# A change to a kernel

A Trainium2 kernel in Tile. Each change is traced through the code before it is run; then its result is given, and at the end why.

## The inputs

From the reference program:

~~~python
kernel_name = 'mk_sandwich_d1_jaxref_r4_06d1b7'
~~~

The reference program's inputs, by name, type and shape:

~~~text
L0_attn_x: float32 [8, 512, 256]
L0_attn_in_proj_w: float32 [1024, 256]
L0_attn_conv_w: float32 [512, 1, 4]
L0_attn_conv_b: float32 [512]
L0_attn_x_proj_w: float32 [33, 512]
L0_attn_dt_proj_w: float32 [512, 1]
L0_attn_dt_proj_b: float32 [512]
L0_attn_A_log: float32 [512, 16]
L0_attn_D: float32 [512]
L0_attn_out_proj_w: float32 [256, 512]
L0_ffn_Wq: float32 [16, 256, 64]
L0_ffn_Wk: float32 [16, 256, 64]
L0_ffn_Wv: float32 [16, 8, 256, 64]
L0_ffn_Wo: float32 [16, 8, 64, 256]
L0_ffn_Wsel_v: float32 [16, 8, 256]
L0_ffn_Wsel_o: float32 [16, 8, 256]
L0_ffn_ln1_g: float32 [256]
L0_ffn_ln1_b: float32 [256]
L0_ffn_ln2_g: float32 [256]
L0_ffn_ln2_b: float32 [256]
L0_ffn_W1: float32 [256, 1024]
L0_ffn_b1: float32 [1024]
L0_ffn_W2: float32 [1024, 256]
L0_ffn_b2: float32 [256]
~~~

## The kernel

This version passes the check below. Lines that stand in the diff are not repeated here, as marked.

~~~python
# ... lines 1 to 3 stand in the diff
from concourse import mybir
from concourse._compat import with_exitstack
from concourse.masks import make_identity
F32 = mybir.dt.float32
AF = mybir.ActivationFunctionType
ALU = mybir.AluOpType
AX = mybir.AxisListType
PSUM = bass.MemoryType.PSUM
P = 128
B, S, D = 8, 512, 256
ND = D // P
NT = S // P
DI, NS, KC = 512, 16, 4
NC = DI // P
NG = 2
H, HP, E, F = 16, 64, 8, 1024
NF = F // P
NROT, BASE = 32, 10000.0
EPS = 1e-5
# ... lines 23 to 28 stand in the diff
    def __init__(self, nc, const, pool):
        self.nc, self.pool = nc, pool
        self.power = const.tile([P, NT], F32, name="minus_half")
        nc.gpsimd.memset(self.power, -0.5)
    def __call__(self, out, rows):
        nc, n = self.nc, len(rows)
        st = self.pool.tile([P, n, 6], F32, tag="ln_st", name="ln_st")
        mv = self.pool.tile([P, n, 2], F32, tag="ln_mv", name="ln_mv")
        rs = self.pool.tile([P, n], F32, tag="ln_rs", name="ln_rs")
# ... lines 38 to 49 stand in the diff
    tc: tile.TileContext,
    x: bass.AP,
    m_in: bass.AP,
    m_chan: bass.AP,
    m_x: bass.AP,
    m_dt: bass.AP,
    m_out: bass.AP,
    wqk: bass.AP,
    wv: bass.AP,
    wo: bass.AP,
    wsel: bass.AP,
    w1: bass.AP,
    b1: bass.AP,
    w2: bass.AP,
    rows: bass.AP,
    rope: bass.AP,
    turn: bass.AP,
    out: bass.AP,
):
    nc = tc.nc
    const = ctx.enter_context(tc.tile_pool(name="const", bufs=1))
    small = ctx.enter_context(tc.tile_pool(name="small", bufs=4))
    ident = const.tile([P, P], F32, name="ident")
    make_identity(nc, ident)
    norm = _Norm(nc, const, small)
    args = (x, m_in, m_chan, m_x, m_dt, m_out, wqk, wv, wo, wsel, w1, b1, w2, rows, rope, turn)
    _layers(tc, ident, norm, *args, out)
def _layers(
    tc, ident, norm, x, m_in, m_chan, m_x, m_dt, m_out, wqk, wv, wo, wsel, w1, b1, w2, rows, rope,
    turn, out,
):
    nc = tc.nc
    with ExitStack() as ctx:
        pool = lambda name, bufs, **kw: ctx.enter_context(tc.tile_pool(name=name, bufs=bufs, **kw))
        const = pool("const1", 1)
        wpool = pool("weights", 2)
        seq = pool("seq", 2)
        big = pool("big", 6)
        half = pool("half", 5)
        work = pool("work", 2)
        one = pool("one", 1)
        step = pool("step", 2)
        small = pool("small1", 4)
        psum = pool("psum", 3, space=PSUM)
        psum_a = pool("psum_a", 1, space=PSUM)
        x1_d = [tc.dram_tile([P, NT, D], F32, name=f"x1_d_{b}") for b in range(B)]
        go_d = [tc.dram_tile([H * E, S], F32, name=f"go_d_{b}") for b in range(B)]
        bc_d = [tc.dram_tile([2 * NS + 1, S], F32, name=f"bc_d_{b}") for b in range(B)]
        wqk_d = [tc.dram_tile([P, 2, ND, P], F32, name=f"wqk_d_{i}") for i in range(H // 2)]
        chan = const.tile([P, NC, NCH], F32, name="chan")
        nc.sync.dma_start(out=chan, in_=m_chan)
        w_x = const.tile([P, NC, 2 * NS + 1], F32, name="w_x")
        nc.sync.dma_start(out=w_x, in_=m_x)
        w_dt = const.tile([P, NC], F32, name="w_dt")
        nc.sync.dma_start(out=w_dt, in_=m_dt.rearrange("o (m p) -> p (o m)", p=P))
        decay = const.tile([P, NC, NS], F32, name="decay")
        nc.scalar.activation(decay, chan[:, :, AL : AL + NS], AF.Exp)
        nc.vector.tensor_scalar(decay, decay, -1.0, None, ALU.mult)
        w_sel = const.tile([P, ND, 2 * H * E], F32, name="w_sel")
        nc.sync.dma_start(out=w_sel, in_=wsel)
        angle = const.tile([P, 2, 1, S], F32, name="angle")
        nc.sync.dma_start(out=angle[:, :, 0, :], in_=rope)
        half_turn = const.tile([P, P], F32, name="half_turn")
        nc.sync.dma_start(out=half_turn, in_=turn)
        b1_t = const.tile([P, NF], F32, name="b1_t")
        nc.sync.dma_start(out=b1_t, in_=b1)
        rows_t = const.tile([P, 5, D], F32, name="rows_t")
        nc.sync.dma_start(
            out=rows_t.rearrange("p r d -> p (r d)"), in_=rows.to_broadcast([P, 5 * D])
        )
        g1, o1, g2, o2, b2_t = (rows_t[:, i : i + 1, :].to_broadcast([P, NT, D]) for i in range(5))
        order = const.tile([P, E], F32, name="order")
        for e in range(E):
            nc.gpsimd.memset(order[:, e : e + 1], float(E - e))
        def scale_queries():
            for i in range(H // 2):
                w = wpool.tile([P, 2, ND, P], F32, tag="wqk", name=f"wqk_s_{i}")
                nc.sync.dma_start(out=w, in_=wqk[i])
                nc.vector.tensor_scalar(w[:, 0], w[:, 0], HP**-0.5, None, ALU.mult)
                nc.sync.dma_start(out=wqk_d[i], in_=w)
        def banks(name):
            return psum.tile([P, 2, S], F32, tag="mm", name=name)
        def to_features(to, frm, name):
            ps = banks(f"ps_tr_{name}")
            for c in range(ND):
# ... lines 135 to 150 stand in the diff
                ps = banks(f"ps_in_{b}_{m}")
                for i in range(2):
                    for c in range(ND):
                        nc.tensor.matmul(
# ... lines 155 to 187 stand in the diff
            row = half.tile([P, S], F32, tag="half", name=f"row_{b}")
# ... lines 189 to 282 stand in the diff
            for t in range(NT):
                for c in range(ND):
                    nc.tensor.matmul(
# ... lines 286 to 295 stand in the diff
            for g, to in ((0, gv), (1, gt)):
# ... lines 297 to 339 stand in the diff
                ps = banks(f"ps_qk_{self.id}")
                for i in range(2):
                    for c in range(ND):
                        nc.tensor.matmul(
# ... lines 344 to 359 stand in the diff
                    self.pt = one.tile([P, 2, NT, S], F32, tag="pt", name=f"pt_{self.id}")
                ps = banks(f"ps_s_{self.id}_{t}")
                for j in range(2):
                    feats = slice(j * HP, j * HP + HP)
                    nc.tensor.matmul(
# ... lines 365 to 384 stand in the diff
                    for i in range(NT):
# ... lines 386 to 391 stand in the diff
            def values(self, k):
                if k == 0:
                    self.v = one.tile([P, 2, NT, HP], F32, tag="v", name=f"v_{self.id}")
                j, t = k // 2, k % 2 * 2
                if t == 0:
                    self.wv = wpool.tile([P, ND, E * HP], F32, tag="wv", name=f"wv_{self.id}_{j}")
                    nc.sync.dma_start(out=self.wv, in_=wv[2 * self.pair + j])
                ps = banks(f"ps_v_{self.id}_{k}")
                for i in range(2):
                    for c in range(ND):
                        nc.tensor.matmul(
# ... lines 403 to 408 stand in the diff
                    ve, ps.rearrange("p a (e i) -> p a e i", i=HP),
                    gate.unsqueeze(3).to_broadcast([P, 2, E, HP]), ALU.mult,
                )
                nc.gpsimd.tensor_tensor(ve[:, :, 0:4], ve[:, :, 0:4], ve[:, :, 4:8], ALU.add)
                nc.gpsimd.tensor_tensor(ve[:, :, 0:2], ve[:, :, 0:2], ve[:, :, 2:4], ALU.add)
                nc.gpsimd.tensor_tensor(
                    self.v[:, j, t : t + 2, :], ve[:, :, 0], ve[:, :, 1], ALU.add
                )
            def attend(self):
                po = banks(f"ps_o_{self.id}")
                for t in range(NT):
                    for j in range(2):
                        nc.tensor.matmul(
# ... lines 422 to 485 stand in the diff
                        at = k * NF // 2 + f + i
                        for c in range(ND):
                            nc.tensor.matmul(
# ... lines 489 to 573 stand in the diff
    ang = inv[:, None] * np.arange(S, dtype=np.float32)[None, :]
    cos, sin = np.ones((HP, S), np.float32), np.zeros((HP, S), np.float32)
    cos[:NROT] = np.tile(np.cos(ang), (2, 1))
    sin[:NROT] = np.tile(np.sin(ang), (2, 1))
    rope = np.stack([np.tile(cos, (2, 1)), np.tile(sin, (2, 1))], 1)
    turn = np.zeros((P, P), np.float32)
    for h in range(2):
        for i in range(half):
            a, b = h * HP + i, h * HP + half + i
            turn[b, a] = -1.0
            turn[a, b] = 1.0
    return rope, turn
def _laid_out(np, v):
    v = {k: np.asarray(a) for k, a in v.items()}
    m = {k[len("L0_attn_"):]: a for k, a in v.items() if k.startswith("L0_attn_")}
    f = {k[len("L0_ffn_"):]: a for k, a in v.items() if k.startswith("L0_ffn_")}
    def blocks(a):
        return np.moveaxis(a.reshape(-1, P, *a.shape[1:]), 0, 1)
    chan = np.concatenate(
        [m["conv_w"][:, 0, :]] + [m[k][:, None] for k in ("conv_b", "dt_proj_b", "D")] + [m["A_log"]], 1
    )
    x_rows = np.concatenate([m["x_proj_w"][1:], m["x_proj_w"][:1]], 0)
    qk = np.stack([f["Wq"], f["Wk"]], 0).reshape(2, H // 2, 2, ND, P, HP)
    qk = qk.transpose(1, 4, 0, 3, 2, 5).reshape(H // 2, P, 2, ND, P)
    wv = f["Wv"].reshape(H, E, ND, P, HP).transpose(0, 3, 2, 1, 4).reshape(H, P, ND, E * HP)
    wo = f["Wo"].reshape(H, E // 2, P, D).transpose(0, 2, 1, 3)
    sel = np.stack([f["Wsel_v"], f["Wsel_o"]], 0).reshape(2 * H * E, D)
    rope, turn = _constants(np)
    return {
        "x": m["x"],
        "m_in": blocks(m["in_proj_w"].T),
        "m_chan": blocks(chan),
        "m_x": blocks(x_rows.T),
        "m_dt": m["dt_proj_w"].reshape(1, DI),
        "m_out": blocks(m["out_proj_w"].T),
        "wqk": qk,
        "wv": wv,
        "wo": wo,
        "wsel": blocks(sel.T),
        "w1": blocks(f["W1"]),
        "b1": blocks(f["b1"]),
        "w2": blocks(f["W2"]),
        "rows": np.concatenate([f[k] for k in ("ln1_g", "ln1_b", "ln2_g", "ln2_b", "b2")])[None],
        "rope": rope,
        "turn": turn,
    }
def kernel(**inputs):
    import numpy as np
    import concourse.bacc as bacc
    from concourse.bass_utils import run_bass_kernel_spmd
    nc = bacc.Bacc("TRN2", target_bir_lowering=False, num_devices=1)
    arrays, args = {}, []
    for name, a in _laid_out(np, inputs).items():
        a = np.ascontiguousarray(a)
        arrays[f"in_{name}_dram"] = a
        dt = mybir.dt.from_np(a.dtype)
        args.append(nc.dram_tensor(f"in_{name}_dram", a.shape, dt, kind="ExternalInput").ap())
    args.append(nc.dram_tensor("out_dram", (B, S, D), F32, kind="ExternalOutput").ap())
    with tile.TileContext(nc) as tc:
        kernel_body(tc, *args)
    r = run_bass_kernel_spmd(nc, [arrays], core_ids=[0])
    return r.results[0]["out_dram"]
~~~

## The check

Each version is built for the chip and then run in the instruction-level simulator with its race detector on. The run must end, and the outputs must be finite and agree with the reference within bounds. A version can fail by a data race, a semaphore race, a deadlock, NaN or inf, wrong values, a read of memory that it has not written, or a refusal by the build. The simulator fills memory that was never written with NaN and refuses most reads of bytes that still belong to an earlier tile. Tile gives a tile its slot at its first write; tiles of one tag take their slots in the order in which the code first writes them, while other ready work may be reordered; a deadlock over slots is found when the kernel is built. The race detector takes semaphore waits and drains, with what follows from them, as order. Queue order serves between TensorE's matmuls and transposes, except in the row-tile case below; on another engine it does not order a compute instruction's write after an earlier compute instruction's read, whatever the distance. It also counts as data races, when nothing orders them, two engines on one PSUM bank and 32-partition quadrant, reads included; two matmuls from different row tiles of one tiling mode into one bank and quadrant; and two Pool instructions in which different Q7 cores both read or both write the same 16 partitions, the cores being counted from each operand's start partition. A wait on an engine's compute instruction covers its earlier compute instructions. Most reads of SBUF or PSUM bytes last written under another tensor's name are refused, padding included.

## Change 1, to the kernel above

~~~diff
--- before.py
+++ after.py
@@ -1,3 +1,4 @@
+import heapq
 from contextlib import ExitStack
 import concourse.bass as bass
 import concourse.tile as tile
@@ -23,6 +24,8 @@
 X0 = 6.5
 S0 = 0.99849881774
 FAR = 1e30
+STEP = 9.6
+MANUAL = {mybir.EngineType.PE, mybir.EngineType.DVE, mybir.EngineType.Activation, mybir.EngineType.Pool}
 CW, CB, DTB, DD, AL = 0, 4, 5, 6, 7
 NCH = AL + NS
 class _Norm:
@@ -38,12 +41,34 @@
         for i, r in enumerate(rows):
             nc.vector.bn_stats(st[:, i, :], r)
             nc.vector.bn_aggr(mv[:, i, :], st[:, i, :])
+            yield 0.7
         nc.vector.tensor_scalar(rs, mv[:, :, 1], EPS, None, ALU.add)
         nc.gpsimd.tensor_tensor(rs, rs, self.power[:, :n], ALU.pow)
+        yield 2.2
         for i, r in enumerate(rows):
             nc.vector.tensor_scalar(
                 out[:, i, :], r, mv[:, i, 0:1], rs[:, i : i + 1], ALU.subtract, ALU.mult
             )
+            yield 0.7
+class _Order:
+    def __init__(self):
+        self.now, self.n, self.queue = 0.0, 0, []
+    def pe(self, us):
+        self.now += us
+    def after(self, us, do):
+        heapq.heappush(self.queue, (self.now + us, self.n, do))
+        self.n += 1
+    def start(self, parts, us=0.0):
+        def go():
+            wait = next(parts, None)
+            if wait is not None:
+                self.after(wait, go)
+        self.after(us, go)
+    def run(self, until=None):
+        while self.queue and (self.queue[0][0] <= self.now if until is None else not until()):
+            at, _, do = heapq.heappop(self.queue)
+            self.now = max(self.now, at)
+            do()
 @with_exitstack
 def kernel_body(
     ctx: ExitStack,
@@ -135,16 +160,23 @@
                 for t in range(NT):
                     nc.tensor.transpose(ps[:, c, bass.ts(t, P)], frm[:, t, bass.ts(c, P)], ident)
             nc.scalar.copy(to, ps)
+        das = [const.tile([P, NG, S], F32, name=f"da_{i}") for i in range(2)]
+        for da in das:
+            nc.gpsimd.memset(da[:, :, 0:1], 0.0)
         n = NT * 2 * H
         state = {}
+        order_of = _Order()
+        pe, after = order_of.pe, order_of.after
         def mamba(b):
             xin = big.tile([P, NT, D], F32, tag="big", name=f"xin_{b}")
             nc.sync.dma_start(out=xin, in_=x[b].rearrange("(t p) d -> p t d", p=P))
             xn = big.tile([P, NT, D], F32, tag="big", name=f"xn_m_{b}")
-            norm(xn, [xin[:, t, :] for t in range(NT)])
-            yield
+            yield 0.1
+            yield from norm(xn, [xin[:, t, :] for t in range(NT)])
             xt = one.tile([P, ND, S], F32, tag="xt_m", name=f"xt_m_{b}")
             to_features(xt, xn, f"m_{b}")
+            pe(1.05)
+            yield 1.5
             def project(m):
                 w = wpool.tile([P, ND, 2 * P], F32, tag="w_m", name=f"w_in_{b}_{m}")
                 nc.sync.dma_start(out=w, in_=m_in[:, :, m * P : (m + 2) * P])
@@ -155,33 +187,37 @@
                             ps[:, i, :], lhsT=w[:, c, bass.ts(i, P)], rhs=xt[:, c, :],
                             start=(c == 0), stop=(c == ND - 1),
                         )
+                pe(3.42)
                 return ps
             xc = one.tile([P, NC, S], F32, tag="xc", name=f"xc_{b}")
+            raw = []
             for m in range(0, NC, 2):
-                yield
                 ps = project(m)
-                for i in range(2):
-                    tap = lambda k: chan[:, m + i, CW + k : CW + k + 1]
-                    to = xc[:, m + i, :]
-                    nc.vector.tensor_scalar(
-                        to, ps[:, i, :], tap(KC - 1), chan[:, m + i, CB : CB + 1], ALU.mult, ALU.add
-                    )
-                    for k in range(KC - 1):
-                        late = KC - 1 - k
-                        nc.vector.scalar_tensor_tensor(
-                            to[:, late:], ps[:, i, : S - late], tap(k), to[:, late:],
-                            ALU.mult, ALU.add,
-                        )
+                raw.append(big.tile([P, 2, S], F32, tag="big", name=f"raw_{b}_{m}"))
+                nc.scalar.copy(raw[-1], ps)
+                yield 1.5
+            for m in range(NC):
+                src, to = raw[m // 2][:, m % 2, :], xc[:, m, :]
+                tap = lambda k: chan[:, m, CW + k : CW + k + 1]
+                nc.vector.tensor_scalar(
+                    to, src, tap(KC - 1), chan[:, m, CB : CB + 1], ALU.mult, ALU.add
+                )
+                for k in range(KC - 1):
+                    yield 0.8
+                    late = KC - 1 - k
+                    nc.vector.scalar_tensor_tensor(
+                        to[:, late:], src[:, : S - late], tap(k), to[:, late:], ALU.mult, ALU.add
+                    )
+                yield 0.8
             nc.scalar.activation(xc, xc, AF.Silu)
-            yield
-            yield
-            yield
+            yield 4.0
             px = banks(f"ps_x_{b}")
             for m in range(NC):
                 nc.tensor.matmul(
                     px[: 2 * NS + 1, 0, :], lhsT=w_x[:, m, :], rhs=xc[:, m, :],
                     start=(m == 0), stop=(m == NC - 1),
                 )
+            pe(3.42)
             bcd = half.tile([2 * NS + 1, S], F32, tag="half", name=f"bcd_{b}")
             nc.scalar.copy(bcd, px[: 2 * NS + 1, 0, :])
             nc.sync.dma_start(out=bc_d[b], in_=bcd)
@@ -189,94 +225,123 @@
             nc.sync.dma_start(
                 out=row, in_=bc_d[b][2 * NS : 2 * NS + 1, :].to_broadcast([P, S])
             )
+            yield 8.0
             dt = one.tile([P, NC, S], F32, tag="dt", name=f"dt_{b}")
             dtx = one.tile([P, NC, S], F32, tag="dtx", name=f"dtx_{b}")
+            us, lns = [], []
             for m in range(0, NC, 2):
-                yield
-                two = slice(m, m + 2)
                 u = big.tile([P, 2, S], F32, tag="big", name=f"u_{b}_{m}")
                 for i in range(2):
                     v = dict(scale=w_dt[:, m + i : m + i + 1], bias=chan[:, m + i, DTB : DTB + 1])
                     nc.scalar.activation(u[:, i, :], row, AF.Abs, **v)
                     nc.scalar.activation(dt[:, m + i, :], row, AF.Relu, **v)
+                    yield 1.4
                 nc.scalar.activation(u, u, AF.Exp, scale=-1.0)
-                ln = big.tile([P, 2, S], F32, tag="big", name=f"ln_{b}_{m}")
-                nc.scalar.activation(ln, u, AF.Ln, bias=1.0)
+                us.append(u)
+                yield 1.1
+            for m in range(0, NC, 2):
+                lns.append(big.tile([P, 2, S], F32, tag="big", name=f"ln_{b}_{m}"))
+                nc.scalar.activation(lns[-1], us[m // 2], AF.Ln, bias=1.0)
+            yield 2.5
+            for m in range(0, NC, 2):
+                two, u, ln = slice(m, m + 2), us[m // 2], lns[m // 2]
                 w = big.tile([P, 2, S], F32, tag="big", name=f"w_{b}_{m}")
                 nc.vector.tensor_scalar(w, u, 1.0, 1.0, ALU.add, ALU.subtract)
+                yield 1.2
                 nc.vector.tensor_tensor(u, u, w, ALU.subtract)
+                yield 1.2
                 nc.vector.tensor_tensor(ln, ln, u, ALU.add)
+                yield 1.2
                 nc.vector.tensor_tensor(dt[:, two], dt[:, two], ln, ALU.add)
+                yield 1.2
                 nc.vector.tensor_tensor(dtx[:, two], dt[:, two], xc[:, two], ALU.mult)
+                yield 1.2
                 for i in range(2):
-                    nc.gpsimd.tensor_scalar(
-                        xc[:, m + i, :], xc[:, m + i, :], chan[:, m + i, DD : DD + 1], 1.0,
-                        ALU.mult, ALU.mult,
-                    )
-            for g in range(0, NS, NG):
-                bt = step.tile([P, NG, S], F32, tag="bt", name=f"bt_{b}_{g}")
-                ct = step.tile([P, NG, S], F32, tag="ct", name=f"ct_{b}_{g}")
-                for to, r in ((bt, g), (ct, NS + g)):
-                    nc.sync.dma_start(
-                        out=to.rearrange("p n s -> p (n s)"),
-                        in_=bc_d[b][r : r + NG, :].rearrange("n s -> (n s)").unsqueeze(0)
-                        .to_broadcast([P, NG * S]),
-                    )
-                for m in range(NC):
-                    yield
-                    yield
-                    da = step.tile([P, NG, S], F32, tag="da", name=f"da_{b}_{g}_{m}")
-                    nc.gpsimd.memset(da[:, :, 0:1], 0.0)
-                    for j in range(NG):
-                        nc.scalar.activation(
-                            da[:, j, 1:S], dt[:, m, 1:S], AF.Exp,
-                            scale=decay[:, m, g + j : g + j + 1],
-                        )
-                    h = step.tile([P, NG, S], F32, tag="h", bufs=3, name=f"h_{b}_{g}_{m}")
-                    nc.vector.tensor_tensor(
-                        h, bt, dtx[:, m : m + 1, :].to_broadcast([P, NG, S]), ALU.mult
-                    )
-                    flat = h.rearrange("p n s -> p (n s)")
-                    nc.vector.tensor_tensor_scan(
-                        flat, da.rearrange("p n s -> p (n s)"), flat, 0.0, ALU.mult, ALU.add
-                    )
-                    nc.vector.tensor_tensor(h, h, ct, ALU.mult)
-                    for j in range(NG):
-                        nc.gpsimd.tensor_tensor(xc[:, m, :], xc[:, m, :], h[:, j, :], ALU.add)
+                    nc.scalar.mul(xc[:, m + i, :], xc[:, m + i, :], chan[:, m + i, DD : DD + 1])
+            def decays(k):
+                g, m = k // NC * NG, k % NC
+                for j in range(NG):
+                    nc.scalar.activation(
+                        das[k % 2][:, j, 1:S], dt[:, m, 1:S], AF.Exp,
+                        scale=decay[:, m, g + j : g + j + 1],
+                    )
+            def add(k, h, j):
+                nc.gpsimd.dma_start(out=xc[:, k % NC, :], in_=h[:, j, :], accum_op=ALU.add)
+            steps = NS // NG * NC
+            decays(0)
+            hs = {}
+            for k in range(steps):
+                g, m = k // NC * NG, k % NC
+                if m == 0:
+                    bt = step.tile([P, NG, S], F32, tag="bt", name=f"bt_{b}_{g}")
+                    ct = step.tile([P, NG, S], F32, tag="ct", name=f"ct_{b}_{g}")
+                    for to, r in ((bt, g), (ct, NS + g)):
+                        nc.sync.dma_start(
+                            out=to.rearrange("p n s -> p (n s)"),
+                            in_=bc_d[b][r : r + NG, :].rearrange("n s -> (n s)").unsqueeze(0)
+                            .to_broadcast([P, NG * S]),
+                        )
+                h = hs[k] = step.tile([P, NG, S], F32, tag="h", bufs=4, name=f"h_{b}_{k}")
+                nc.vector.tensor_tensor(
+                    h, bt, dtx[:, m : m + 1, :].to_broadcast([P, NG, S]), ALU.mult
+                )
+                if k:
+                    add(k - 1, hs[k - 1], 0)
+                if k > 1:
+                    add(k - 2, hs.pop(k - 2), 1)
+                yield STEP * 0.3
+                flat = h.rearrange("p n s -> p (n s)")
+                nc.vector.tensor_tensor_scan(
+                    flat, das[k % 2].rearrange("p n s -> p (n s)"), flat, 0.0, ALU.mult, ALU.add
+                )
+                if k + 1 < steps:
+                    decays(k + 1)
+                yield STEP * 0.4
+                nc.vector.tensor_tensor(h, h, ct, ALU.mult)
+                yield STEP * 0.3
+            add(steps - 1, hs[steps - 1], 0)
+            add(steps - 2, hs[steps - 2], 1)
+            add(steps - 1, hs[steps - 1], 1)
+            sz = []
             for m in range(0, NC, 2):
-                yield
                 ps = project(NC + m)
-                sz = big.tile([P, 2, S], F32, tag="big", name=f"sz_{b}_{m}")
-                nc.scalar.activation(sz, ps, AF.Silu)
-                nc.vector.tensor_tensor(xc[:, m : m + 2], xc[:, m : m + 2], sz, ALU.mult)
+                sz.append(big.tile([P, 2, S], F32, tag="big", name=f"sz_{b}_{m}"))
+                nc.scalar.activation(sz[-1], ps, AF.Silu)
+                yield 1.5
             xin = big.tile([P, NT, D], F32, tag="big", name=f"xin_1_{b}")
             nc.sync.dma_start(out=xin, in_=x[b].rearrange("(t p) d -> p t d", p=P))
-            yield
-            yield
+            yield 3.0
+            for m in range(0, NC, 2):
+                nc.vector.tensor_tensor(xc[:, m : m + 2], xc[:, m : m + 2], sz[m // 2], ALU.mult)
+                yield 1.3
             w = []
             for m in range(0, NC, 2):
                 w.append(wpool.tile([P, 2, D], F32, tag="w_m", name=f"w_out_{b}_{m}"))
                 nc.sync.dma_start(out=w[-1], in_=m_out[:, m : m + 2, :])
             po = banks(f"ps_out_{b}").rearrange("p a (t d) -> p (a t) d", d=D)
             for t in range(NT):
-                if t == 2:
-                    yield
                 for m in range(NC):
                     nc.tensor.matmul(
                         po[:, t, :], lhsT=xc[:, m, bass.ts(t, P)], rhs=w[m // 2][:, m % 2, :],
                         start=(m == 0), stop=(m == NC - 1),
                     )
+                pe(1.71)
+                if t == 1:
+                    yield 0.0
             x1 = big.tile([P, NT, D], F32, tag="big", name=f"x1_{b}")
-            norm(x1, [po[:, t, :] for t in range(NT)])
+            nc.scalar.copy(x1, po)
+            yield 1.2
+            yield from norm(x1, [x1[:, t, :] for t in range(NT)])
             nc.vector.tensor_tensor(x1, x1, xin, ALU.add)
             nc.sync.dma_start(out=x1_d[b], in_=x1)
+            yield 1.3
             xn = big.tile([P, NT, D], F32, tag="big", name=f"xn_{b}")
-            norm(xn, [x1[:, t, :] for t in range(NT)])
-            for _ in range(3):
-                yield
+            yield from norm(xn, [x1[:, t, :] for t in range(NT)])
+            yield 0.5
             xt = seq.tile([P, ND, S], F32, tag="xt", name=f"xt_{b}")
             to_features(xt, xn, f"g_{b}")
-            yield
+            pe(1.05)
+            yield 2.0
             key = big.tile([P, n, E], F32, tag="big", name=f"key_{b}")
             s = big.tile([P, n, E], F32, tag="big", name=f"s_{b}")
             ps = banks(f"ps_sel_{b}")
@@ -286,10 +351,13 @@
                         ps[:, t // 2, bass.ts(t % 2, 2 * H * E)], lhsT=xt[:, c, bass.ts(t, P)],
                         rhs=w_sel[:, c, :], start=(c == 0), stop=(c == ND - 1),
                     )
+            pe(3.42)
             flat = ps.rearrange("p a (n e) -> p (a n) e", e=E)
+            nc.vector.tensor_scalar(key, flat, X0, None, ALU.min)
             nc.scalar.activation(s, flat, AF.Exp, scale=-1.0)
-            nc.vector.tensor_scalar(key, flat, X0, None, ALU.min)
+            yield 1.5
             nc.vector.tensor_scalar(s, s, 1.0, None, ALU.add)
+            yield 1.2
             gv = seq.tile([P, NT, H, E], F32, tag="gv", name=f"gv_{b}")
             gt = half.tile([P, NT, H, E], F32, tag="half", name=f"gt_{b}")
             which = "p (t g h) e -> p t g h e"
@@ -297,43 +365,56 @@
                 mine = lambda tile: tile.rearrange(which, t=NT, g=2)[:, :, g]
                 sg, kg = mine(s), mine(key)
                 nc.vector.reciprocal(sg, sg)
+                yield 3.3
                 a = half.tile([P, NT, H, E], F32, tag="half", name=f"a_{b}_{g}")
                 nc.vector.tensor_scalar(a, sg, S0, 0.0, ALU.subtract, ALU.max)
+                yield 0.7
                 nc.vector.scalar_tensor_tensor(kg, a, 16.0, kg, ALU.mult, ALU.add)
+                yield 0.7
                 for k in range(2):
                     hit = half.tile([P, NT, H, E], F32, tag="half", name=f"hit_{b}_{g}_{k}")
                     top = small.tile([P, NT, H], F32, tag="top", bufs=1, name=f"top_{b}_{g}_{k}")
                     wide = top.unsqueeze(3).to_broadcast([P, NT, H, E])
                     nc.vector.tensor_reduce(top, kg, AX.X, ALU.max)
+                    yield 0.7
                     nc.vector.tensor_tensor(hit, kg, wide, ALU.is_equal)
+                    yield 0.7
                     nc.vector.tensor_tensor(
                         hit, hit, order.unsqueeze(1).unsqueeze(1).to_broadcast([P, NT, H, E]),
                         ALU.mult,
                     )
+                    yield 0.7
                     nc.vector.tensor_reduce(top, hit, AX.X, ALU.max)
+                    yield 0.7
                     nc.vector.tensor_tensor(hit, hit, wide, ALU.is_equal)
+                    yield 0.7
                     if k == 0:
                         nc.vector.scalar_tensor_tensor(kg, hit, -FAR, kg, ALU.mult, ALU.add)
+                        yield 0.7
                         nc.vector.tensor_tensor(to, sg, hit, ALU.mult)
                     else:
                         nc.vector.tensor_tensor(hit, sg, hit, ALU.mult)
+                        yield 0.7
                         nc.vector.tensor_tensor(to, to, hit, ALU.add)
-            state[b] = xt, gv
-            for _ in range(8):
-                yield
+                    yield 0.7
+                if g == 0:
+                    state[b] = xt, gv
+            yield 1.0
             ps = banks(f"ps_go_{b}")
             for t in range(NT):
                 nc.tensor.transpose(
                     ps[:, 0, bass.ts(t, P)], gt[:, t].rearrange("p h e -> p (h e)"), ident
                 )
+            pe(0.6)
             go = half.tile([P, S], F32, tag="half", name=f"go_{b}")
             nc.scalar.copy(go, ps[:, 0, :])
             nc.sync.dma_start(out=go_d[b], in_=go)
+            gated.add(b)
         class Pair:
             def __init__(self, b, pair):
                 self.b, self.pair, self.id = b, pair, f"{b}_{pair}"
                 self.xt, self.gv = state[b]
-                self.p = {}
+                self.p, self.og = {}, {}
             def project(self):
                 w = wpool.tile([P, 2, ND, P], F32, tag="wqk", name=f"wqk_{self.id}")
                 nc.sync.dma_start(out=w, in_=wqk_d[self.pair])
@@ -344,16 +425,22 @@
                             ps[:, i, :], lhsT=w[:, i, c, :], rhs=self.xt[:, c, :],
                             start=(c == 0), stop=(c == ND - 1),
                         )
-                self.sin = work.tile([P, 2, S], F32, tag="og", name=f"sin_{self.id}")
-                nc.vector.tensor_tensor(self.sin, ps, angle[:, 1].to_broadcast([P, 2, S]), ALU.mult)
+                pe(3.42)
+                self.sin = work.tile([P, 2, S], F32, tag="p", name=f"sin_{self.id}")
+                nc.vector.tensor_tensor(
+                    self.sin, ps, angle[:, 1].to_broadcast([P, 2, S]), ALU.mult
+                )
                 self.qk = one.tile([P, 2, S], F32, tag="qk", name=f"qk_{self.id}")
-                nc.vector.tensor_tensor(self.qk, ps, angle[:, 0].to_broadcast([P, 2, S]), ALU.mult)
+                nc.vector.tensor_tensor(
+                    self.qk, ps, angle[:, 0].to_broadcast([P, 2, S]), ALU.mult
+                )
             def rotate(self):
                 pr = banks(f"ps_turn_{self.id}")
                 for i in range(2):
                     nc.tensor.matmul(
                         pr[:, i, :], lhsT=half_turn, rhs=self.sin[:, i, :], start=True, stop=True
                     )
+                pe(1.71)
                 nc.vector.tensor_tensor(self.qk, self.qk, pr, ALU.add)
             def scores(self, t):
                 if t == 0:
@@ -365,20 +452,23 @@
                         ps[:, j, :], lhsT=self.qk[feats, 0, bass.ts(t, P)], rhs=self.qk[feats, 1, :],
                         start=True, stop=True,
                     )
-                with tc.high_priority(400):
-                    low = small.tile([P, 2], F32, tag="low", name=f"low_{self.id}_{t}")
-                    nc.vector.tensor_reduce(low, ps, AX.X, ALU.max, negate=True)
-                    p = work.tile([P, 2, S], F32, tag="p", name=f"p_{self.id}_{t}")
-                    total = small.tile([P, 2], F32, tag="total", name=f"total_{self.id}_{t}")
+                pe(1.13)
+                low = small.tile([P, 2], F32, tag="low", name=f"low_{self.id}_{t}")
+                nc.vector.tensor_reduce(low, ps, AX.X, ALU.max, negate=True)
+                p = self.p[t] = work.tile([P, 2, S], F32, tag="p", name=f"p_{self.id}_{t}")
+                total = small.tile([P, 2], F32, tag="total", name=f"total_{self.id}_{t}")
+                def exponentials():
                     for j in range(2):
                         nc.scalar.activation(
                             p[:, j, :], ps[:, j, :], AF.Exp, bias=low[:, j : j + 1],
                             accum_out=total[:, j : j + 1],
                         )
-                nc.vector.reciprocal(total, total)
-                for j in range(2):
-                    nc.scalar.mul(p[:, j, :], p[:, j, :], total[:, j : j + 1])
-                self.p[t] = p
+                def scaled():
+                    nc.vector.reciprocal(total, total)
+                    for j in range(2):
+                        nc.scalar.mul(p[:, j, :], p[:, j, :], total[:, j : j + 1])
+                after(1.3, exponentials)
+                after(3.4, scaled)
             def turn_over(self, t):
                 pp = banks(f"ps_pt_{self.id}_{t}")
                 for j in range(2):
@@ -386,6 +476,7 @@
                         nc.tensor.transpose(
                             pp[:, j, bass.ts(i, P)], self.p[t][:, j, bass.ts(i, P)], ident
                         )
+                pe(1.05)
                 nc.scalar.copy(
                     self.pt[:, :, :, bass.ts(t, P)], pp.rearrange("p j (i q) -> p j i q", q=P)
                 )
@@ -403,6 +494,7 @@
                             ps[:, i, :], lhsT=self.xt[:, c, bass.ts(t + i, P)],
                             rhs=self.wv[:, c, :], start=(c == 0), stop=(c == ND - 1),
                         )
+                pe(3.42)
                 ve = work.tile([P, 2, E, HP], F32, tag="ve", name=f"ve_{self.id}_{k}")
                 gate = self.gv[:, t : t + 2, 2 * self.pair + j, :]
                 nc.vector.tensor_tensor(
@@ -422,64 +514,75 @@
                             po[j * HP : j * HP + HP, 0, :], lhsT=self.v[:, j, t, :],
                             rhs=self.pt[:, j, t, :], start=(t == 0), stop=(t == NT - 1),
                         )
+                pe(4.4)
                 self.o = one.tile([P, 1, S], F32, tag="o", name=f"o_{self.id}")
                 nc.scalar.copy(self.o, po[:, 0:1, :])
-            def add_output(self, q):
-                if self.pair == 0 and q == 0:
-                    sums[self.b] = psum_a.tile([P, ND, S], F32, tag="sum", name=f"ps_a_{self.b}")
-                pa = sums[self.b]
-                w = wpool.tile([P, 2, D], F32, tag="wo", bufs=3, name=f"wo_{self.id}_{q}")
+                after(0.8, lambda: self.weigh(0))
+                after(2.0, lambda: self.weigh(1))
+            def weigh(self, q):
                 gb = wpool.tile([P, 2, S], F32, tag="gb", name=f"gb_{self.id}_{q}")
                 for j in range(2):
-                    heads = slice(j * HP, j * HP + HP)
                     r = (2 * self.pair + j) * E + 2 * q
                     nc.sync.dma_start(
-                        out=gb[heads].rearrange("p e s -> p (e s)"),
+                        out=gb[j * HP : j * HP + HP].rearrange("p e s -> p (e s)"),
                         in_=go_d[self.b][r : r + 2, :].rearrange("e s -> (e s)")
                         .unsqueeze(0).to_broadcast([HP, 2 * S]),
                     )
-                    nc.sync.dma_start(
-                        out=w[heads],
-                        in_=wo[2 * self.pair + j][:, q, :].rearrange("(i p) d -> p i d", i=2),
-                    )
-                og = work.tile([P, 2, S], F32, tag="og", name=f"og_{self.id}_{q}")
-                nc.vector.tensor_tensor(
-                    og, self.o.to_broadcast([P, 2, S]), gb, ALU.mult
-                )
-                for i in range(2):
-                    k = 2 * q + i
-                    for c in range(ND):
-                        nc.tensor.matmul(
-                            pa[:, c, :], lhsT=w[:, i, bass.ts(c, P)], rhs=og[:, i, :],
-                            start=(self.pair == 0 and k == 0),
-                            stop=(self.pair == H // 2 - 1 and k == E - 1),
-                        )
+                og = self.og[q] = work.tile([P, 2, S], F32, tag="og", name=f"og_{self.id}_{q}")
+                nc.vector.tensor_tensor(og, self.o.to_broadcast([P, 2, S]), gb, ALU.mult)
+            def add_output(self, k):
+                if self.pair == 0 and k == 0:
+                    sums[self.b] = psum_a.tile([P, ND, S], F32, tag="sum", name=f"ps_a_{self.b}")
+                pa, q, i = sums[self.b], k // 2, k % 2
+                if i == 0:
+                    w = self.wo = wpool.tile(
+                        [P, 2, D], F32, tag="wo", bufs=3, name=f"wo_{self.id}_{q}"
+                    )
+                    for j in range(2):
+                        nc.sync.dma_start(
+                            out=w[j * HP : j * HP + HP],
+                            in_=wo[2 * self.pair + j][:, q, :].rearrange("(i p) d -> p i d", i=2),
+                        )
+                for c in range(ND):
+                    nc.tensor.matmul(
+                        pa[:, c, :], lhsT=self.wo[:, i, bass.ts(c, P)], rhs=self.og[q][:, i, :],
+                        start=(self.pair == 0 and k == 0),
+                        stop=(self.pair == H // 2 - 1 and k == E - 1),
+                    )
+                pe(1.71)
+                if i == 1 and q + 2 < E // 2:
+                    self.weigh(q + 2)
         def feed_forward(b, pa):
-            xt, _ = state[b]
+            xt, _ = state.pop(b)
             acc = big.tile([P, ND, S], F32, tag="big", name=f"acc_{b}")
             nc.vector.tensor_tensor(acc, xt, pa, ALU.add)
-            yield
+            yield 2.0
             ps = banks(f"ps_acc_{b}")
             ps = ps.rearrange("p a (t d) -> p (a t) d", d=D)
             for t in range(NT):
                 for c in range(ND):
                     nc.tensor.transpose(ps[:, t, bass.ts(c, P)], acc[:, c, bass.ts(t, P)], ident)
+            pe(1.05)
             y = big.tile([P, NT, D], F32, tag="big", name=f"y_{b}")
-            norm(y, [ps[:, t, :] for t in range(NT)])
+            nc.scalar.copy(y, ps)
+            yield 2.0
+            slow = 2.0
+            for wait in norm(y, [y[:, t, :] for t in range(NT)]):
+                yield wait * slow
             nc.vector.tensor_tensor(y, y, g1, ALU.mult)
+            yield 1.3 * slow
             nc.vector.tensor_tensor(y, y, o1, ALU.add)
-            yield
-            yield
-            yield
+            yield 1.3 * slow
             yt = big.tile([P, ND, S], F32, tag="big", name=f"yt_{b}")
             to_features(yt, y, f"f_{b}")
+            pe(1.05)
+            yield 2.0
             nc.vector.tensor_tensor(y, y, b2_t, ALU.add)
             for k in range(2):
                 w = big.tile([P, ND, F // 2], F32, tag="big", name=f"w1_{b}_{k}")
                 nc.sync.dma_start(out=w, in_=w1[:, :, k * F // 2 : (k + 1) * F // 2])
                 hid = []
                 for f in range(0, NF // 2, 2):
-                    yield
                     ps = banks(f"ps_f1_{b}_{k}_{f}")
                     h = big.tile([P, 2, S], F32, tag="big", name=f"hid_{b}_{k}_{f}")
                     for i in range(2):
@@ -489,85 +592,77 @@
                                 ps[:, i, :], lhsT=w[:, c, bass.ts(f + i, P)], rhs=yt[:, c, :],
                                 start=(c == 0), stop=(c == ND - 1),
                             )
+                        pe(1.71)
                         nc.scalar.activation(
                             h[:, i, :], ps[:, i, :], AF.Relu, bias=b1_t[:, at : at + 1]
                         )
                     hid.append(h)
+                    yield 6.0
                 w = big.tile([P, NF // 2, D], F32, tag="big", name=f"w2_{b}_{k}")
                 nc.sync.dma_start(out=w, in_=w2[:, k * NF // 2 : (k + 1) * NF // 2, :])
-                yield
                 ps = banks(f"ps_f2_{b}_{k}").rearrange("p a (t d) -> p (a t) d", d=D)
                 for t in range(NT):
-                    if t == 2:
-                        yield
                     for f in range(NF // 2):
                         nc.tensor.matmul(
                             ps[:, t, :], lhsT=hid[f // 2][:, f % 2, bass.ts(t, P)], rhs=w[:, f, :],
                             start=(f == 0), stop=(f == NF // 2 - 1),
                         )
+                    pe(1.71)
+                    if t == 1:
+                        yield 0.0
                 nc.vector.tensor_tensor(y, y, ps, ALU.add)
+                yield 6.0
             z = big.tile([P, NT, D], F32, tag="big", name=f"z_{b}")
-            norm(z, [y[:, t, :] for t in range(NT)])
-            nc.vector.tensor_tensor(z, z, g2, ALU.mult)
-            nc.vector.tensor_tensor(z, z, o2, ALU.add)
             x1 = big.tile([P, NT, D], F32, tag="big", name=f"x1_f_{b}")
             nc.sync.dma_start(out=x1, in_=x1_d[b])
-            norm(z, [z[:, t, :] for t in range(NT)])
+            for wait in norm(z, [y[:, t, :] for t in range(NT)]):
+                yield wait * slow
+            nc.vector.tensor_tensor(z, z, g2, ALU.mult)
+            yield 1.3 * slow
+            nc.vector.tensor_tensor(z, z, o2, ALU.add)
+            yield 1.3 * slow
+            for wait in norm(z, [z[:, t, :] for t in range(NT)]):
+                yield wait * slow
             nc.vector.tensor_tensor(z, z, x1, ALU.add)
             nc.sync.dma_start(out=out[b].rearrange("(t p) d -> p t d", p=P), in_=z)
-        sums = {}
-        side = []
-        def aside():
-            for s in list(side):
-                if next(s, side) is side:
-                    side.remove(s)
+        sums, gated = {}, set()
         def ahead(n):
-            back = lambda q: last and last.add_output(q)
-            n.project()
-            n.values(0)
-            n.rotate()
             for part in (
-                lambda: back(0),
-                lambda: n.scores(0),
-                lambda: n.values(1),
-                lambda: n.scores(1),
-                lambda: back(1),
-                lambda: n.turn_over(0),
-                lambda: n.scores(2),
-                lambda: n.values(2),
-                lambda: n.turn_over(1),
-                lambda: n.scores(3),
-                lambda: back(2),
-                lambda: n.turn_over(2),
-                lambda: n.values(3),
-                lambda: n.turn_over(3),
-                lambda: back(3),
+                n.project, "v0", n.rotate, 0, 1, "s0", "v1", "s1", 2, 3, "t0", "s2", "v2", "t1",
+                "s3", 4, 5, "v3", "t2", 6, "t3", 7,
             ):
-                part()
-                aside()
+                if isinstance(part, int):
+                    if last:
+                        last.add_output(part)
+                elif isinstance(part, str):
+                    {"v": n.values, "s": n.scores, "t": n.turn_over}[part[0]](int(part[1]))
+                else:
+                    part()
+                order_of.run()
         last = None
-        with tc.manual_schedule(engines={mybir.EngineType.PE}):
-            for _ in mamba(0):
-                pass
+        with tc.manual_schedule(engines=MANUAL):
+            order_of.start(mamba(0))
+            order_of.run(lambda: 0 in gated)
             scale_queries()
             for b in range(B):
                 if b + 1 < B:
-                    side.append(mamba(b + 1))
+                    order_of.start(mamba(b + 1))
                 for pair in range(H // 2):
                     now = Pair(b, pair)
                     ahead(now)
                     if pair == 0 and b:
-                        side.append(feed_forward(b - 1, sums[b - 1]))
+                        order_of.start(feed_forward(b - 1, sums[b - 1]))
                     now.attend()
+                    order_of.run()
                     last = now
-                for s in side:
-                    for _ in s:
-                        pass
-                side.clear()
-            for q in range(4):
-                last.add_output(q)
-            for _ in feed_forward(B - 1, sums[B - 1]):
-                pass
+                if b + 1 < B:
+                    order_of.run(lambda: b + 1 in state)
+            order_of.run(lambda: 1 in last.og)
+            for k in range(E):
+                last.add_output(k)
+                order_of.run()
+            order_of.start(feed_forward(B - 1, sums[B - 1]))
+            order_of.run(lambda: not order_of.queue)
 def _constants(np):
     half = NROT // 2
     inv = np.float32(BASE) ** (-np.arange(half, dtype=np.float32) / np.float32(half))
~~~

### Trace

1. The hunks, in order.
   - `heapq` is imported; `STEP` and `MANUAL` (PE, DVE, Activation, Pool) are added.
   - `_Norm.__call__` becomes a generator with timed yields; `_Order` is a heap of timed callbacks.
   - `das`: two const tiles with column 0 zeroed replace step tag "da".
   - `mamba`: copies `raw` into tag "big", and keeps lists `raw`, `us`, `lns`, `sz` (all "big") across yields. The scan uses `das[k % 2]` and tag "h" with 4 slots. The sums into `xc` become Pool DMAs with `accum_op`.
   - `state[b]` is set after g = 0; `gated` marks the `go_d` store.
   - `Pair`: `sin` moves from "og" to "p"; exponentials and scaling are deferred; `weigh` is split from `add_output`.
   - `feed_forward`: `y` is copied from PSUM, with timed yields. The main loop calls `order_of.run()` after each part.

2. SBUF total, in bytes per partition, small tiles rounded to 32 B. Const with ident and the two `das` is 21792. Weights 30720, seq 12288, big 24576, half 10240, work 24576. One is 53248, step 32768 (bt 8, ct 8, h 16 KiB). The small pools are 640 + 512. The sum is 211360 against about 208 KiB, so it fits by about 1,400 B. PSUM is 3 × 2 + 2 = 8 banks.

3. Is `p[t]` written before `turn_over(t)` reads it? `scores(0)` ends at T+1.13 and `scaled` is due at T+4.53. `v1` ends at T+4.55, so it is emitted before t0. With `last` None the tightest later case is s3 at 13.46, with scaling at 16.86, and v3 ends at 16.88. The writes are emitted first in each case.

4. Tag "p" (2 slots): the order is sin, p0, p1, p2, p3. p1 needs sin, whose last reader `rotate` is earlier; p2 needs p0 (t0 precedes s2); p3 needs p1 (t1 precedes s3). Tag "og": `weigh(q + 2)` follows all the matmuls of q. Neither tag blocks.

5. Scan. `add(k-1, …, 0)` and `add(k-2, …, 1)` follow the ct multiply of those steps; the tail issues 31/0, 30/1, 31/1, so all 64 sums occur. h_k reuses the slot of h_{k-4}, whose last add is emitted at step k-2. `das` column 0 stays zero because `decays` writes only `1:S`. The DMA page of the Trainium skill warns that an accumulate loses another write landing between its read and its write. Successive adds name the same `xc` row, and Tile sees that overlap and makes the waits.

6. Does `weigh(0)` read `go_d[b]` before it is stored? After `state[b]` is set, 18 resumes remain up to `ps_go`. Each `run()` after a part gives about one resume, since `after` counts from `self.now`. The store is emitted around part 18 (v3), before `attend`, so the read comes later.

7. PSUM "mm" across yields: `po` and `ps_f2` yield 0.0 midway and are resumed in the same `run()`. With a pending score tile that makes three live, and the pending `exponentials` is popped before a fourth is asked for. It holds.

8. Tag "big", 6 slots, with two generators alive for b = 1 after pair 0: `mamba(2)` and `feed_forward(0)`. How many tiles are open together? All their compute is on engines in `MANUAL`, so the emission order is the queue order. A new tile needs a slot whose readers do not wait, in a queue or by data, behind its first write.

9. Pair 0 by hand (time 0 at its start). `mamba(2)` loads xin after project (3.42) and runs nine norm resumes to 21.07. `to_features` comes at t0, project 0 at v2 and project 2 at s3. The convolution starts after add_output(4), at about 38.45. By the attend run it has done 8 of 16 conv resumes, and `feed_forward(0)` writes `acc` there with yield 2.0.

10. Pair 1, clock restarted at 0.
   - Project, 3.42: two conv resumes; `acc` is transposed, `y` copied (acc is free), next at 6.47.
   - v0 to v1 (7.89 to 17.57): conv ends; `feed_forward` does four stats at waits of 1.4, then the rs step, next at 21.97.
   - s1, 18.70: Silu, next at 22.70. At t0, 23.17: `px`, PE to 26.59, `yield 8.0` until 34.59.
   - add_output(4), 35.03: `u` for m = 0 is opened; `y * g1` is done, next at 37.63.
   - v3, 40.16: `y + o1`, next at 42.76.
   - add_output(6), 42.92: `u` for m = 2 is opened; `yt` is written, next at 45.97. Live: u0, u2, y, yt.
   - add_output(7), 46.73: `feed_forward` opens `w1_0_0` and `hid_0_0_0`, PE to 50.15, `yield 6.0` until 56.15. Live: u0, u2, y, yt, w1, hid0, which is six of six. `mamba` then emits u2's exponential, next at 51.25.
   - attend, 54.55: `mamba` resumes at `lns.append(big.tile(...))` and `nc.scalar.activation(lns[-1], us[m // 2], AF.Ln, bias=1.0)`, twice. These are tiles seven and eight.

11. Can any of the six be free when ln0 is first written? u0 is read by that `Ln` itself and by the later `w` and subtract; u2 likewise. `y` is read by the later `nc.vector.tensor_tensor(y, y, ps, ALU.add)`. `yt` and `w1` are read by the second hidden block, due at 56.15. `hid0` is read by the `ps_f2` matmuls after that. All of these come after the Ln in emission order.

12. The cycle: Activation stops at the Ln of ln0, waiting for a slot. The Relu of hid2 (`nc.scalar.activation(h[:, i, :], …)`) is queued behind the Ln. So the `ps_f2` matmuls cannot run, and hid0 and y are not released; u0 and u2 wait for the Ln. None of these four tiles frees its slot.

13. Does a small timing shift avoid it? With w0, mamba holds u0, u2, ln0, ln2, w0 = five; `y` and `yt` add two, giving seven even without w1 and hid. `yt` lives through all of `feed_forward`'s hidden blocks, so a shift of a few parts still fails. For b = 0 there is no `feed_forward` and five fit, as they do in the prologue.

14. Weighing: space, the deferred `p` writes, `go_d` and the PSUM banks close. The "big" tag is exhausted in a fixed order at b = 1, pair 1, and the slot wait is circular, so the build should report a deadlock before any simulation. The remaining doubt is the unprinted detail of `manual_schedule`; the forecast is a deadlock.

Verdict before the run: it deadlocks (chance of passing: 8 in 100).

### Result

The version deadlocked.

~~~text
DeadlockException: Deadlock detected!
Tile w_out_2_0_5195 (needed by I-5196, InstDMACopy from kernel.py::320) is waiting for a slot of tag 'w_m' of pool 'weights' (bufs=2); all of that tag's slots are held by w_in_2_4_5173, w_in_2_6_5182.
Tile bt_2_4_4309 (needed by I-4311, InstDMACopy from kernel.py::279) is waiting for a slot of tag 'bt' of pool 'step' (bufs=2); all of that tag's slots are held by bt_2_0_3674, bt_2_2_3977.
Tile ct_2_4_4310 (needed by I-4312, InstDMACopy from kernel.py::279) is waiting for a slot of tag 'ct' of pool 'step' (bufs=2); all of that tag's slots are held by ct_2_0_3675, ct_2_2_3978.
Tile wv_1_3_0_3858 (needed by I-3859, InstDMACopy from kernel.py::489) is waiting for a slot of tag 'wv' of pool 'weights' (bufs=2); all of that tag's slots are held by wv_1_2_0_3536, wv_1_2_1_3696.
Tile wo_1_1_3_3793 (needed by I-3794, InstDMACopy from kernel.py::542) is waiting for a slot of tag 'wo' of pool 'weights' (bufs=3); all of that tag's slots are held by wo_1_1_0_3554, wo_1_1_1_3634, wo_1_1_2_3726.
Tile ln_2_0_3500 (needed by I-3501, InstActivation from kernel.py::244) is waiting for a slot of tag 'big' of pool 'big' (bufs=6); all of that tag's slots are held by hid_0_0_0_3481, u_2_0_3409, u_2_2_3449, w1_0_0_3478, y_0_3237, yt_0_3452.
Tile wqk_1_5_4333 (needed by I-4334, InstDMACopy from kernel.py::420) is waiting for a slot of tag 'wqk' of pool 'weights' (bufs=2); all of that tag's slots are held by wqk_1_3_3834, wqk_1_4_4093.
Tile gb_1_2_0_3845 (needed by I-3846, InstDMACopy from kernel.py::526) is waiting for a slot of tag 'gb' of pool 'weights' (bufs=2); all of that tag's slots are held by gb_1_1_2_3583, gb_1_1_3_3644.
If the tiles on a line above must be live at the same time, raise bufs= for their tag or give some of them another tag.
  line 727, in kernel: with tile.TileContext(nc) as tc:
~~~

## Trying a fix

Step 10's sixth resident tile and steps 11 and 12's cycle are the line for `ln_2_0_3500`: six held `big` slots, I-3501 the seventh first write. The other lines are downstream. Only about 1,400 B remain, so `feed_forward` and `mamba` must take turns holding these tiles.

~~~diff
--- before.py
+++ after.py
@@ -268,4 +268,5 @@
             def add(k, h, j):
                 nc.gpsimd.dma_start(out=xc[:, k % NC, :], in_=h[:, j, :], accum_op=ALU.add)
+            scans.add(b)
             steps = NS // NG * NC
             decays(0)
@@ -303,4 +304,6 @@
             add(steps - 2, hs[steps - 2], 1)
             add(steps - 1, hs[steps - 1], 1)
+            while b > 1 and b - 2 not in fed:
+                yield 2.0
             sz = []
             for m in range(0, NC, 2):
@@ -557,4 +560,6 @@
             acc = big.tile([P, ND, S], F32, tag="big", name=f"acc_{b}")
             nc.vector.tensor_tensor(acc, xt, pa, ALU.add)
+            while b + 2 < B and b + 2 not in scans:
+                yield 2.0
             yield 2.0
             ps = banks(f"ps_acc_{b}")
@@ -626,5 +631,6 @@
             nc.vector.tensor_tensor(z, z, x1, ALU.add)
             nc.sync.dma_start(out=out[b].rearrange("(t p) d -> p t d", p=P), in_=z)
-        sums, gated = {}, set()
+            fed.add(b)
+        sums, gated, scans, fed = {}, set(), set(), set()
         def ahead(n):
             for part in (
~~~

Before its scan `mamba` peaks at u0, u2, ln0, ln2 and w0; with `acc` that is six. During the scan it holds none, and `feed_forward` peaks at five. `acc` still frees the PSUM sums before pair 1, and no tile is added. Polling cannot be circular, since the pre-scan part waits for nothing. The remaining risk is a fault that the deadlock hid, such as a race around the accumulating DMAs; a pass is more likely than not. Chance of passing: 66 in 100.

The patched version passed the check.

The run confirms that the deadlock is gone and that no other check failed; the patched version was not run on a chip. The patch cures the fault for the check and gives up the overlap of `feed_forward` beyond `acc` with all that `mamba` does before its scan, and the guard on `fed` rules out an overlap with what `mamba` does after it. The run does not show whether the `fed` guard ever holds `mamba` back: the scan has 96 yields and the parked part 42, so `feed_forward` likely ends first. "must take turns" is too strong: holding fewer of these tiles at once is another possible route, which was not run.

## Why change 1 failed

The rule that decides the case: tiles of one tag are first written in code order, and a slot stays taken until its tile's last access, here a read, which a fixed engine order can place behind the waiting write.

The earlier kernel fixed only PE order, so other engines' ready work could be reordered, and it used `u`, `ln` and `w` within one m, three tiles per resume.

On a chip. The build stops while the instructions are being ordered, so no program exists and nothing reaches a chip.

The trace in hindsight. Steps 10 to 12 decided it, and the six tiles they name are those of the printed line for `ln_2_0_3500`.

Step 5's clause "Successive adds name the same `xc` row" is wrong as written: the two adds of one step name one row, with adds to other rows issued between them.

Step 14's doubt about unprinted `manual_schedule` is settled for this case by the deadlock. Step 5's claim that Tile orders the accumulating DMAs rests on Tile's general dependency tracking; the patched version keeps those lines and met no race in the simulator. Step 13's statement that a shift of a few parts still fails is not run.

To carry over. Where the order on an engine is fixed, count at each first write the tiles of its tag that still have an access emitted later. If they fill the tag's slots, the write waits for those accesses, and it deadlocks when they in turn wait behind it. Pay attention to loops split so that lists of tiles stay open across yields.
